# A change to a kernel

A Trainium2 kernel in Tile for eight cores. Each change is traced through the code before it is run; then its result is given, and at the end why.

## The inputs

From the reference program:

~~~python
kernel_name = 'mk_vit_tower_d1_tok_img1024_r4_a7ff59'
~~~

The reference program's inputs, by name, type and shape, before any split over the cores:

~~~text
x: bfloat16 [64, 3, 64, 64]
L0_tok_W1: bfloat16 [768, 256]
L0_tok_b1: bfloat16 [256]
L0_tok_W2: bfloat16 [256, 256]
L0_tok_b2: bfloat16 [256]
L0_attn_B_w: bfloat16 [64, 256]
L0_attn_C_w: bfloat16 [256, 64]
L0_attn_gate_w: bfloat16 [256, 256]
L0_attn_gate_b: bfloat16 [256]
L0_attn_log_decay: bfloat16 [256]
L0_ffn_rW1: bfloat16 [256, 512]
L0_ffn_rb1: bfloat16 [512]
L0_ffn_rW2: bfloat16 [512, 4]
L0_ffn_rb2: bfloat16 [4]
L0_ffn_We1: bfloat16 [4, 256, 1024]
L0_ffn_be1: bfloat16 [4, 1024]
L0_ffn_We2: bfloat16 [4, 1024, 256]
L0_ffn_be2: bfloat16 [4, 256]
~~~

## The kernel

This version passes the check below.

~~~python
import math
from contextlib import ExitStack
import concourse.bass as bass
import concourse.tile as tile
from concourse import mybir
from concourse.libnrt import (
    PhysicalAddress,
    get_dma_mask_from_physical,
    logical_to_physical_core_id,
)
from concourse.masks import make_identity
BF = mybir.dt.bfloat16
F32 = mybir.dt.float32
FR = mybir.dt.float32r
ALU = mybir.AluOpType
ACT = mybir.ActivationFunctionType
ET = mybir.EngineType
AX = mybir.AxisListType
P = 128
E = 4
EPS = 1e-5
def input_shard_spec() -> dict[str, tuple]:
    return {"x": (("core_a", "core_b", "hbm"), None, None, None)}
def kernel(tc: tile.TileContext, ins: dict, outs: list) -> None:
    nc = tc.nc
    out = outs[0]
    with (
        tc.tile_pool(name="w", bufs=1) as wp,
        tc.tile_pool(name="a", bufs=1) as ap,
        tc.tile_pool(name="ps", bufs=1, space=bass.MemoryType.PSUM) as pp,
        tc.manual_schedule(engines={ET.PE, ET.Activation, ET.DVE, ET.Pool, ET.SP}),
        ExitStack() as stack,
    ):
        gath = wp.tile([P, 7, 256], BF, name="gath")
        def open_cc():
            return stack.enter_context(
                tc.collective(replica_groups=[list(range(8))], shared_outs=[gath[:]], sems=1)
            )
        res, cc = _compute(nc, wp, ap, pp, ins, gath, open_cc)
        (recv,) = cc.sems
        rows = out[:, :, :].rearrange("b l d -> (b l) d")
        nc.sync.dma_start(out=rows[0:128, :], in_=res[:])
        for arm in tc.SwitchCoreId([ET.Pool], n=128):
            rank = arm.logical % 8
            root = PhysicalAddress.from_phys(
                logical_to_physical_core_id(arm.logical - rank, arm.node_id_4, trn_type="TRN2")
            )
            if rank == 0:
                total = 0
                for r in range(1, 8):
                    src = logical_to_physical_core_id(arm.logical + r, arm.node_id_4, trn_type="TRN2")
                    total += bin(get_dma_mask_from_physical(src, int(arm) % 128)).count("1")
                cc.wait_entry_barrier(synchronizes=[gath[:]])
                cc.wait_inc(recv, total, acquire=[gath[:]])
            else:
                dst_phys = logical_to_physical_core_id(arm.logical - rank, arm.node_id_4, trn_type="TRN2")
                cc.remote_dma(
                    gath[:, rank - 1, :],
                    res[:],
                    remote_sem=recv,
                    pid=root.pnc,
                    routing_id=root.rid,
                    dma_engine_mask=get_dma_mask_from_physical(int(arm) % 128, dst_phys),
                )
        nc.sync.dma_start(out=rows[128:1024, :].rearrange("(r p) d -> p r d", p=P), in_=gath[:])
def _compute(nc, wp, ap, pp, ins, gath, open_cc):
    x = ins["x"]
    W1, b1, W2, b2 = (ins["L0_tok_" + k] for k in ("W1", "b1", "W2", "b2"))
    Bw, Cw, gw = ins["L0_attn_B_w"], ins["L0_attn_C_w"], ins["L0_attn_gate_w"]
    gb, ld = ins["L0_attn_gate_b"], ins["L0_attn_log_decay"]
    rW1, rb1, rW2, rb2 = (ins["L0_ffn_" + k] for k in ("rW1", "rb1", "rW2", "rb2"))
    We1, be1, We2, be2 = (ins["L0_ffn_" + k] for k in ("We1", "be1", "We2", "be2"))
    pe, dve, act, pool, sp = nc.tensor, nc.vector, nc.scalar, nc.gpsimd, nc.sync
    wz = wp.tile([P, P], BF, name="wz")
    dve.memset(wz[:], 0.0)
    ones = wp.tile([P, P], BF, name="ones")
    dve.memset(ones[:], 1.0)
    be1r = wp.tile([P, P], BF, name="be1r")
    dve.memset(be1r[:], 0.0)
    warm = ap.tile([1, 1], F32, name="warm")
    act.activation(out=warm[:], in_=ones[0:1, 0:1], func=ACT.Silu)
    rw2c = wp.tile([P, 16], BF, name="rw2c")
    rb1c = wp.tile([P, 4], BF, name="rb1c")
    be2r = wp.tile([P, 256], BF, name="be2r")
    act.copy(out=be2r[:], in_=wz[:, 0:1].to_broadcast([P, 256]))
    b2r = wp.tile([P, 257], FR, name="b2r")
    act.copy(out=b2r[:], in_=wz[:, 0:1].to_broadcast([P, 257]))
    onesr = wp.tile([P, P], FR, name="onesr")
    act.copy(out=onesr[:], in_=ones[:])
    identf = wp.tile([P, P], F32, name="identf")
    make_identity(nc, identf[:])
    xv = x[:, :, :, :].flatten().rearrange("(p h f) -> h p f", p=96, h=2)
    xs = [wp.tile([96, 512], BF, name=f"xs{ph}") for ph in range(2)]
    for ph in range(2):
        sp.dma_start(out=xs[ph][:], in_=xv[ph])
    w1s = [wp.tile([P, 3, 256], BF, name=f"w1s{ph}") for ph in range(2)]
    W1v = W1[:, :].rearrange("(c ph p) d -> ph p c d", ph=2, p=P)
    sp.dma_start(out=w1s[0][:], in_=W1v[0])
    sp.dma_start(out=w1s[1][:], in_=W1v[1])
    w2s = wp.tile([P, 2, 256], BF, name="w2s")
    sp.dma_start(out=w2s[:], in_=W2[:, :].rearrange("(k p) d -> p k d", p=P))
    b2s = wp.tile([1, 256], BF, name="b2s")
    pool.dma_start(out=b2s[:], in_=b2[:].unsqueeze(0))
    ldc = wp.tile([P, 2], BF, name="ldc")
    pool.dma_start(out=ldc[:], in_=ld[:].rearrange("(c p) -> p c", p=P))
    b1c = wp.tile([P, 2], BF, name="b1c")
    pool.dma_start(out=b1c[:], in_=b1[:].rearrange("(c p) -> p c", p=P))
    pool.dma_start(out=be1r[0:32, :], in_=be1[:, :].rearrange("e (k p) -> (e k) p", p=P))
    pool.dma_start(out=rb1c[:], in_=rb1[:].rearrange("(n i) -> n i", i=4))
    cs = wp.tile([P, 2, 64], BF, name="cs")
    sp.dma_start(out=cs[:], in_=Cw[:, :].rearrange("(k p) s -> p k s", p=P))
    gws = wp.tile([P, 2, 256], BF, name="gws")
    sp.dma_start(out=gws[:], in_=gw[:, :].rearrange("(k p) d -> p k d", p=P))
    bs = wp.tile([P, 256], BF, name="bs")
    sp.dma_start(out=bs[:], in_=Bw[:, :].unsqueeze(0).to_broadcast([2, 64, 256]))
    gbb = wp.tile([P, 256], BF, name="gbb")
    rw1s = wp.tile([P, 2, 512], BF, name="rw1s")
    sp.dma_start(out=rw1s[:], in_=rW1[:, :].rearrange("(k p) d -> p k d", p=P))
    sp.dma_start(out=gbb[:], in_=gb[:].partition_broadcast(P))
    sp.dma_start(out=rw2c[:], in_=rW2[:, :].rearrange("(n i) e -> n (i e)", i=4))
    rb2b = wp.tile([P, 4], BF, name="rb2b")
    we1s = [wp.tile([P, 2, 1024], BF, name=f"we1_{e}") for e in range(E)]
    we2s = [wp.tile([P, 8, 256], BF, name=f"we2_{e}") for e in range(E)]
    def load_e(t, src, e):
        sp.dma_start(out=t[e][:], in_=src[e].rearrange("(k p) d -> p k d", p=P))
    load_e(we1s, We1, 0)
    sp.dma_start(out=rb2b[:], in_=rb2[:].partition_broadcast(P))
    sp.dma_start(out=be2r[0:4, :], in_=be2[:, :])
    for e in range(1, E):
        load_e(we1s, We1, e)
        load_e(we2s, We2, e - 1)
    load_e(we2s, We2, 3)
    ltf = wp.tile([P, P], F32, name="ltf")
    pool.memset(ltf[:], 0.5)
    pool.affine_select(
        out=ltf[:], in_=ltf[:], compare_op=ALU.is_gt, fill=0.0, base=0,
        pattern=[[1, P]], channel_multiplier=-1,
    )
    pool.affine_select(
        out=ltf[:], in_=ltf[:], compare_op=ALU.is_ge, fill=0.0, base=0,
        pattern=[[-16, 8], [0, 16]], channel_multiplier=1,
    )
    ebase = wp.tile([P, 4], F32, name="ebase")
    pool.memset(ebase[:], math.e)
    mhalf = wp.tile([P, 1], F32, name="mhalf")
    pool.memset(mhalf[:], -0.5)
    lgp = ap.tile([P, 8], F32, name="lgp")
    pool.memset(lgp[:], -3.0e38)
    pw = ap.tile([P, 2, 16], F32, name="pw")
    pool.memset(pw[:], 1.0)
    ident = wp.tile([P, P], BF, name="ident")
    dve.tensor_copy(out=ident[:], in_=identf[:])
    identr = wp.tile([P, P], FR, name="identr")
    ct = ap.tile([P, 256], BF, name="ct")
    dve.memset(ct[:], 0.0)
    dve.memset(gath[:], 0.0)
    def bank(tag, shape, name, dt=F32):
        return pp.tile(shape, dt, tag=tag, bufs=1, name=name)
    def spin(n, cols=128, tag="c1"):
        wps = bank(tag, [P, 512], "wps")
        for _ in range(n):
            pe.matmul(wps[:, 0:cols], lhsT=wz[:, 0:128], rhs=wz[:, 0:cols], start=True, stop=True)
    spin(20)
    xq = ap.tile([96, 2, 4, P], BF, name="xq")
    xT = ap.tile([P, 2, 4, 96], BF, name="xT")
    for ph in range(2):
        for gh in range(2):
            g2 = slice(gh * 2, gh * 2 + 2)
            (act.copy if ph and gh else dve.tensor_copy)(
                out=xq[:, ph, g2].rearrange("r g (p q) -> r g p q", p=8),
                in_=xs[ph][:].rearrange("r (p g q) -> r g p q", p=8, g=4)[:, g2],
            )
    for ph in range(2):
        for gh in range(2):
            xps = bank(("b0", "b1", "a2", "a3")[ph * 2 + gh], [P, 2, 96], "xps", BF)
            for g in range(2):
                pe.transpose(xps[:, g, :], xq[:, ph, gh * 2 + g, :], ident[:96, :96])
            dve.tensor_copy(out=xT[:, ph, gh * 2 : gh * 2 + 2], in_=xps[:])
    xTv = xT[:].rearrange("p h g (b c y) -> p h c b y g", c=3, y=4)
    h = bank("c0", [P, 258], "h")
    act.activation(out=h[:, 0:1], in_=wz[:, 0:1], func=ACT.Copy, bias=math.sqrt(256.0 * EPS))
    bm = ap.tile([1, 1], F32, name="bm")
    bj = ap.tile([1, 256], F32, name="bj")
    act.activation(out=bj[:], in_=b2s[:], func=ACT.Copy, scale=-1.0 / 256, accum_out=bm[:])
    act.activation(out=b2r[0:1, 0:256], in_=b2s[:], func=ACT.Identity, bias=bm[:])
    act.copy(out=b2r[0:1, 256:257], in_=bm[:])
    dve.tensor_scalar(out=identr[:], in0=identf[:], scalar1=16.0, scalar2=None, op0=ALU.mult)
    cwT = ap.tile([P, P], BF, name="cwT")
    dve.memset(cwT[:], 0.0)
    th = ap.tile([P, 2], F32, name="th")
    act.activation(out=th[:], in_=ldc[:], func=ACT.Tanh, scale=0.5)
    wm = ap.tile([P, 2], F32, name="wm")
    wj = ap.tile([P, 2, 256], BF, name="wj")
    for k in range(2):
        dve.tensor_scalar(
            out=wj[:, k], in0=w2s[:, k, :], scalar1=-1.0 / 256, scalar2=0.0, op0=ALU.mult, op1=ALU.add,
            accum_out=wm[:, k : k + 1],
        )
    w2c = wp.tile([P, 2, 257], FR, name="w2c")
    for k in range(2):
        dve.tensor_scalar(
            out=w2c[:, k, 0:256], in0=w2s[:, k, :], scalar1=wm[:, k : k + 1], scalar2=None, op0=ALU.add
        )
    h1T = ap.tile([P, 2, P], FR, name="h1T")
    hps = [bank(f"a{m}", [P, P], f"hps{m}") for m in range(2)]
    for ph in range(2):
        for m in range(2):
            for c in range(3):
                pe.matmul(
                    hps[m][:], lhsT=w1s[ph][:, c, m * P : (m + 1) * P], rhs=xTv[:, ph, c],
                    start=(ph == 0 and c == 0), stop=(ph == 1 and c == 2),
                )
    for m in range(2):
        act.activation(out=h1T[:, m, :], in_=hps[m][:], func=ACT.Silu, bias=b1c[:, m : m + 1])
    hTp = [bank(f"b{m}", [P, P], f"hTp{m}") for m in range(2)]
    pe.matmul(h[:, 1:258], lhsT=onesr[:], rhs=b2r[:], start=True, stop=False)
    for m in range(2):
        pe.matmul(hTp[m][:], lhsT=b2r[:, m * P : (m + 1) * P], rhs=onesr[:], start=True, stop=False)
    cps = bank("a2", [P, P], "cps", BF)
    pe.transpose(cps[:], cs[:].rearrange("p k s -> p (k s)"), ident[:])
    for k in range(2):
        dve.tensor_copy(out=ct[k * 64 : k * 64 + 64, k * P : (k + 1) * P], in_=cps[k * 64 : k * 64 + 64, :])
    def gate_t(c):
        t = bank(("a3", "a0")[c], [P, 256], "gps", BF)
        for k in range(2):
            pe.transpose(t[:, k * P : (k + 1) * P], gws[:, k, c * P : (c + 1) * P], ident[:])
        return t
    mgg = [wp.tile([P, 256], FR, name=f"mgg{c}") for c in range(2)]
    mgb = [wp.tile([P, 256], FR, name=f"mgb{c}") for c in range(2)]
    for c in range(2):
        gps = gate_t(c)
        (act.copy if c else dve.tensor_copy)(out=mgg[c][:], in_=gps[:])
    dec = pw[:, :, 1:2]
    pool.tensor_scalar(out=dec, in0=th[:].unsqueeze(2), scalar1=0.5, scalar2=0.5, op0=ALU.mult, op1=ALU.add)
    pool.tensor_tensor(out=pw[:, :, 2:3], in0=dec, in1=dec, op=ALU.mult)
    pool.tensor_copy(out=w2c[:, :, 256:257], in_=wm[:].unsqueeze(2))
    for w in (2, 4, 8):
        n = min(2 * w, 15) - w
        pool.tensor_tensor(
            out=pw[:, :, w + 1 : w + 1 + n], in0=pw[:, :, 1 : 1 + n],
            in1=pw[:, :, w : w + 1].to_broadcast([P, 2, n]), op=ALU.mult,
        )
    pwt = ap.tile([P, 2, 8, 16], F32, name="pwt")
    pool.tensor_copy(out=pwt[:], in_=pw[:].unsqueeze(2).to_broadcast([P, 2, 8, 16]))
    for c in range(2):
        pe.matmul(h[:, 1:258], lhsT=h1T[:, c, :], rhs=w2c[:, c, :], start=False, stop=(c == 1))
    for m in range(2):
        for c in range(2):
            pe.matmul(
                hTp[m][:], lhsT=w2c[:, c, m * P : (m + 1) * P], rhs=h1T[:, c, :], start=False, stop=(c == 1),
            )
    ve1 = ap.tile([P, 1], F32, name="ve1")
    sqj = ap.tile([P, 258], F32, name="sqj")
    act.activation(
        out=sqj[:, 0:257], in_=h[:, 0:257], func=ACT.Square, scale=1.0 / 16, accum_out=ve1[:]
    )
    hT = ap.tile([P, 2, P], FR, name="hT")
    dve.tensor_copy(out=hT[:, 0], in_=hTp[0][:])
    act.copy(out=hT[:, 1], in_=hTp[1][:])
    mps = [bank(f"a{q + 1}", [P, 256], f"mps{q}") for q in range(2)]
    for q in (0, 1):
        pe.matmul(mps[q][:], lhsT=bs[:, q * P : (q + 1) * P], rhs=ct[:], start=True, stop=True)
    dve.tensor_copy(out=mgb[0][:], in_=mps[0][:])
    act.copy(out=mgb[1][:], in_=mps[1][:])
    rs1 = ap.tile([P, 1], F32, name="rs1")
    pool.tensor_tensor(out=rs1[:], in0=ve1[:], in1=mhalf[:], op=ALU.pow)
    lt = wp.tile([P, P], FR, name="lt")
    rw1r = wp.tile([P, 2, 512], FR, name="rw1r")
    pool.tensor_copy(out=rw1r[:], in_=rw1s[:])
    rb1f = wp.tile([P, 512], FR, name="rb1f")
    rb1b = wp.tile([P, 4, P], BF, name="rb1b")
    rw2b = wp.tile([P, 16, P], BF, name="rw2b")
    def bcast(i, tag):
        t = bank(tag, [P, 8, P], "rw2p", BF)
        for j in range(8):
            pe.transpose(t[:, j], rw2c[:, i * 8 + j : i * 8 + j + 1].to_broadcast([P, P]), ident[:])
        return t
    aps = bank("c1", [P, 256], "aps")
    for c in range(2):
        pe.transpose(aps[:, c * P : (c + 1) * P], pwt[:, c].rearrange("p b l -> p (b l)"), identf[:])
    atab = ap.tile([P, 256], F32, name="atab")
    act.copy(out=atab[:], in_=aps[:])
    act.activation(out=lt[:], in_=ltf[:], func=ACT.Copy, scale=rs1[:])
    bgg = bank("a3", [P, 256], "bgg")
    for c in range(2):
        pe.matmul(bgg[:], lhsT=hT[:, c, :], rhs=mgg[c][:], start=(c == 0), stop=(c == 1))
    bgb = bank("a0", [P, 256], "bgb")
    for c in range(2):
        pe.matmul(bgb[:], lhsT=hT[:, c, :], rhs=mgb[c][:], start=(c == 0), stop=(c == 1))
    hb = ap.tile([P, 257], F32, name="hb")
    act.copy(out=hb[:], in_=h[:, 1:258])
    hmean = hb[:, 256:257]
    bep = bank("b1", [P, P], "bep", BF)
    pe.transpose(bep[:], be1r[:], ident[:])
    be1c = wp.tile([P, 32], BF, name="be1c")
    act.copy(out=be1c[:], in_=bep[:, 0:32])
    rbp = bank("b0", [P, 4, P], "rbp", BF)
    for i in range(4):
        pe.transpose(rbp[:, i], rb1c[:, i : i + 1].to_broadcast([P, P]), ident[:])
    bc0 = bcast(0, "c1")
    v = ap.tile([P, 256], FR, name="v")
    gl = ap.tile([P, 256], F32, name="gl")
    seen = ap.tile([P, 4], F32, name="seen")
    dve.tensor_copy(out=seen[:, 0:1], in_=gbb[:, 0:1])
    dve.tensor_copy(out=seen[:, 1:2], in_=rs1[:])
    dve.scalar_tensor_tensor(
        out=gl[:], in0=bgg[:], scalar=rs1[:], in1=gbb[:], op0=ALU.mult, op1=ALU.add
    )
    halves = [slice(0, P), slice(P, 256)]
    for q in halves:
        dve.tensor_tensor(out=v[:, q], in0=bgb[:, q], in1=atab[:, q], op=ALU.mult)
    dve.tensor_copy(out=rb1b[:], in_=rbp[:])
    cc = open_cc()
    pool.tensor_copy(out=rb1f[:].rearrange("p (n i) -> p i n", i=4), in_=rb1b[:])
    gate = ap.tile([P, 256], F32, name="gate")
    act.activation(out=gate[:], in_=gl[:], func=ACT.Tanh, scale=0.5)
    act.activation(out=warm[:], in_=ones[0:1, 0:1], func=ACT.Gelu)
    hsp = [bank(t, [P, P], "hsp") for t in ("b1", "a0")]
    for i, q in enumerate(halves):
        pe.matmul(hsp[i][:], lhsT=lt[:], rhs=v[:, q], start=True, stop=True)
    dve.tensor_copy(out=seen[:, 2:3], in_=gate[:, 0:1])
    y = ap.tile([P, 256], F32, name="y")
    s2 = ap.tile([P, 2], F32, name="s2")
    for i, q in enumerate(halves):
        dve.scalar_tensor_tensor(
            out=y[:, q], in0=gate[:, q], scalar=1.0, in1=hsp[i][:], op0=ALU.add, op1=ALU.mult,
            accum_out=s2[:, i : i + 1],
        )
    h2x = ap.tile([P, 257], F32, name="h2x")
    h2 = h2x[:, 0:256]
    dve.tensor_tensor(out=h2[:, halves[0]], in0=y[:, halves[0]], in1=hb[:, halves[0]], op=ALU.add)
    negm = ap.tile([P, 1], F32, name="negm")
    dve.tensor_scalar(
        out=negm[:], in0=s2[:, 0:1], scalar1=s2[:, 1:2], scalar2=-1.0 / 256, op0=ALU.add, op1=ALU.mult
    )
    dve.tensor_tensor(out=h2[:, halves[1]], in0=y[:, halves[1]], in1=hb[:, halves[1]], op=ALU.add)
    def sel(k, c0, n):
        return ident[:k, c0 : c0 + n].unsqueeze(2).to_broadcast([k, n, P])
    lps = {}
    for i, tag in enumerate(("a1", "a2", "a3", "a0")):
        lp = bank(tag, [P, 4, P], "lp")
        pe.matmul(lp[:], lhsT=be1r[:], rhs=sel(P, i * 4, 4), start=True, stop=False)
        lps[i] = lp
    bc2 = bank("b0", [P, 8, P], "rw2p", BF)
    def bcast2(js):
        for j in js:
            pe.transpose(bc2[:, j], rw2c[:, 8 + j : 9 + j].to_broadcast([P, P]), ident[:])
    bcast2(range(4))
    x2u = [bank(t, [P, P], "x2u") for t in ("b1", "c0")]
    ve2 = ap.tile([P, 1], F32, name="ve2")
    act.activation(out=h2x[:, 256:257], in_=negm[:], func=ACT.Copy, scale=-1.0, bias=math.sqrt(256.0 * EPS))
    act.activation(out=sqj[:, 0:257], in_=h2x[:], func=ACT.Square, bias=negm[:], accum_out=ve2[:])
    act.copy(out=rw2b[:, 0:8], in_=bc0[:])
    h2c = ap.tile([P, 256], FR, name="h2c")
    for q in halves:
        dve.tensor_scalar(out=h2c[:, q], in0=h2[:, q], scalar1=negm[:], scalar2=None, op0=ALU.add)
    rs2 = ap.tile([P, 1], F32, name="rs2")
    pool.tensor_tensor(out=rs2[:], in0=ve2[:], in1=mhalf[:], op=ALU.pow)
    for c in range(2):
        pe.matmul(x2u[c][:], lhsT=h2c[:, c * P : (c + 1) * P], rhs=identr[:], start=True, stop=True)
    bcast2(range(4, 8))
    x2r = ap.tile([P, 2, P], FR, name="x2r")
    dve.tensor_copy(out=x2r[:, 0], in_=x2u[0][:])
    dve.tensor_copy(out=x2r[:, 1], in_=x2u[1][:])
    act.copy(out=rw2b[:, 8:12], in_=bc2[:, 0:4])
    dg = ap.tile([P, P], FR, name="dg")
    dve.tensor_scalar(out=dg[:], in0=identr[:], scalar1=rs2[:], scalar2=None, op0=ALU.mult)
    dgs = ap.tile([P, P], FR, name="dgs")
    dve.tensor_scalar(
        out=dgs[:], in0=identf[:], scalar1=rs2[:], scalar2=ve2[:], op0=ALU.mult, op1=ALU.mult
    )
    rhp = bank("b1", [P, 512], "rhp")
    pe.matmul(rhp[:], lhsT=x2r[:, 0, :], rhs=rw1r[:, 0, :], start=True, stop=False)
    pe.matmul(rhp[:], lhsT=x2r[:, 1, :], rhs=rw1r[:, 1, :], start=False, stop=False)
    x2p = [bank(t, [P, P], "x2p") for t in ("c1", "c0")]
    for c in range(2):
        pe.matmul(x2p[c][:], lhsT=h2c[:, c * P : (c + 1) * P], rhs=dg[:], start=True, stop=True)
    x2b = ap.tile([P, 2, P], BF, name="x2b")
    dve.tensor_copy(out=x2b[:, 0], in_=x2p[0][:])
    act.copy(out=x2b[:, 1], in_=x2p[1][:])
    dve.tensor_copy(out=rw2b[:, 12:16], in_=bc2[:, 4:8])
    pe.matmul(rhp[:], lhsT=dgs[:], rhs=rb1f[:], start=False, stop=True)
    h2m = ap.tile([P, 256], F32, name="h2m")
    dve.tensor_scalar(out=h2m[:], in0=h2, scalar1=hmean, scalar2=None, op0=ALU.subtract)
    hTe = {}
    def l1(e, b, between=None):
        lp = lps.pop(e * 2 + b)
        for j, c in [(i // 2, i % 2) for i in range(8)] if e + b else [(i % 4, i // 4) for i in range(8)]:
            col = (b * 4 + j) * P
            if between is not None and j == 2 and c == 0:
                between()
            pe.matmul(
                lp[:, j, :], lhsT=we1s[e][:, c, col : col + P], rhs=x2b[:, c, :],
                start=False, stop=(j == 3 and c == 1), skip_group_check=(e >= 2),
            )
        if b == 0:
            t = ap.tile([P, 8, P], BF, tag="hTe", bufs=2, name="hTe")
            hTe[e] = t
        act.activation(out=hTe[e][:, b * 4 : b * 4 + 4, :], in_=lp[:], func=ACT.Gelu)
    def preload(i):
        lp = bank(("a1", "a2", "a3", "a0")[i % 4], [P, 4, P], "lp")
        act.copy(out=lp[:], in_=be1c[:, i * 4 : i * 4 + 4].unsqueeze(2).to_broadcast([P, 4, P]))
        lps[i] = lp
    def l2(e, tag, lo=0, hi=256, between=None):
        yo = bank(tag, [P, hi - lo], "yo")
        for j in range(8):
            if j == 3 and between is not None:
                between()
            pe.matmul(yo[:], lhsT=hTe[e][:, j, :], rhs=we2s[e][:, j, lo:hi], start=(j == 0), stop=(j == 7))
        return yo
    rh = ap.tile([P, 512], F32, name="rh")
    act.activation(out=rh[:], in_=rhp[:], func=ACT.Gelu, scale=rs2[:])
    l1(0, 0)
    l1(0, 1)
    preload(4)
    l1(1, 0)
    preload(5)
    l1(1, 1)
    preload(6)
    preload(7)
    yo0 = l2(0, "b0")
    lgq = ap.tile([P, 4], F32, name="lgq")
    lgj = [ap.tile([P, 4, P], F32, name=f"lgj{e}") for e in range(E)]
    rw2v = rw2b[:].rearrange("p (i e) n -> p e i n", e=4)
    rhv = rh[:].rearrange("p (n i) -> p i n", i=4)
    for e in range(E):
        dve.scalar_tensor_tensor(
            out=lgj[e][:], in0=rhv, scalar=1.0, in1=rw2v[:, e], op0=ALU.mult, op1=ALU.mult,
            accum_out=lgq[:, e : e + 1],
        )
    dve.tensor_tensor(out=lgp[:, 0:4], in0=lgq[:], in1=rb2b[:], op=ALU.add)
    top = ap.tile([P, 8], F32, name="top")
    dve.max(out=top[:], in_=lgp[:])
    dl = ap.tile([P, 4], F32, name="dl")
    dve.tensor_scalar(out=dl[:], in0=lgp[:, 0:4], scalar1=top[:, 0:1], scalar2=None, op0=ALU.subtract)
    ex = ap.tile([P, 4], F32, name="ex")
    pool.tensor_tensor(out=ex[:], in0=ebase[:], in1=dl[:], op=ALU.pow)
    ssum = ap.tile([P, 1], F32, name="ssum")
    dve.tensor_reduce(out=ssum[:], in_=ex[:], axis=AX.X, op=ALU.add)
    rsum = ap.tile([P, 1], F32, name="rsum")
    dve.reciprocal(out=rsum[:], in_=ssum[:])
    cw0 = ap.tile([P, 4], F32, name="cw0")
    dve.scalar_tensor_tensor(
        out=cw0[:], in0=lgp[:, 0:4], scalar=top[:, 1:2], in1=ex[:], op0=ALU.is_ge, op1=ALU.mult
    )
    cw = ap.tile([P, 4], F32, name="cw")
    dve.tensor_scalar(out=cw[:], in0=cw0[:], scalar1=rsum[:], scalar2=None, op0=ALU.mult)
    res = ap.tile([P, 256], BF, name="res")
    def accum(yo, e, prev, out_t, lo=0, hi=256):
        dve.scalar_tensor_tensor(
            out=out_t, in0=yo[:], scalar=cw[:, e : e + 1], in1=prev[:, lo:hi], op0=ALU.mult, op1=ALU.add
        )
    acc = [ap.tile([P, 256], F32, name=f"acc{i}") for i in range(4)]
    l1(2, 0)
    l1(2, 1)
    yo1 = l2(1, "b1")
    l1(3, 0)
    cwp = bank("a1", [4, P], "cwp")
    l1(3, 1, lambda: pe.transpose(cwp[:], cw[:], identf[:]))
    accum(yo0, 0, h2m, acc[0][:])
    dve.tensor_copy(out=cwT[0:4, :], in_=cwp[:])
    accum(yo1, 1, acc[0], acc[1][:])
    bp = bank("a2", [P, 256], "bp")
    yo2 = l2(2, "c0", between=lambda: pe.matmul(bp[:], lhsT=cwT[:], rhs=be2r[:], start=True, stop=True))
    dve.tensor_tensor(out=acc[2][:], in0=bp[:], in1=acc[1][:], op=ALU.add)
    accum(yo2, 2, acc[2], acc[3][:])
    yo3 = l2(3, "b0", 0, 192)
    accum(yo3, 3, acc[3], res[:, 0:192], 0, 192)
    yo4 = l2(3, "c1", 192, 256)
    accum(yo4, 3, acc[3], res[:, 192:256], 192, 256)
    return res, cc
~~~

## The check

Each version is built for the chip and then run in the instruction-level simulator with its race detector on. The run must end, and the outputs must be finite and agree with the reference within bounds. A version can fail by a data race, a semaphore race, a deadlock, NaN or inf, wrong values, a read of memory that it has not written, or a refusal by the build. The simulator fills memory that was never written with NaN and refuses most reads of bytes that still belong to an earlier tile. Tile gives a tile its slot at its first write; tiles of one tag take their slots in the order in which the code first writes them, while other ready work may be reordered; a deadlock over slots is found when the kernel is built.

## Change 1, to the kernel above

~~~diff
--- before.py
+++ after.py
@@ -129,17 +129,9 @@
     for e in range(1, E):
         load_e(we1s, We1, e)
         load_e(we2s, We2, e - 1)
-    load_e(we2s, We2, 3)
-    ltf = wp.tile([P, P], F32, name="ltf")
-    pool.memset(ltf[:], 0.5)
-    pool.affine_select(
-        out=ltf[:], in_=ltf[:], compare_op=ALU.is_gt, fill=0.0, base=0,
-        pattern=[[1, P]], channel_multiplier=-1,
-    )
-    pool.affine_select(
-        out=ltf[:], in_=ltf[:], compare_op=ALU.is_ge, fill=0.0, base=0,
-        pattern=[[-16, 8], [0, 16]], channel_multiplier=1,
-    )
+    last = We2[E - 1].rearrange("(k p) d -> p k d", p=P)
+    for j in (0, 4):
+        sp.dma_start(out=we2s[E - 1][:, j : j + 4], in_=last[:, j : j + 4])
     ebase = wp.tile([P, 4], F32, name="ebase")
     pool.memset(ebase[:], math.e)
     mhalf = wp.tile([P, 1], F32, name="mhalf")
@@ -263,23 +255,35 @@
     dve.tensor_copy(out=mgb[0][:], in_=mps[0][:])
     act.copy(out=mgb[1][:], in_=mps[1][:])
     rs1 = ap.tile([P, 1], F32, name="rs1")
+    ltf = wp.tile([P, P], F32, name="ltf")
+    pool.memset(ltf[:], 0.5)
+    pool.affine_select(
+        out=ltf[:], in_=ltf[:], compare_op=ALU.is_gt, fill=0.0, base=0,
+        pattern=[[1, P]], channel_multiplier=-1,
+    )
+    pool.affine_select(
+        out=ltf[:], in_=ltf[:], compare_op=ALU.is_ge, fill=0.0, base=0,
+        pattern=[[-16, 8], [0, 16]], channel_multiplier=1,
+    )
     pool.tensor_tensor(out=rs1[:], in0=ve1[:], in1=mhalf[:], op=ALU.pow)
     lt = wp.tile([P, P], FR, name="lt")
     rw1r = wp.tile([P, 2, 512], FR, name="rw1r")
-    pool.tensor_copy(out=rw1r[:], in_=rw1s[:])
-    rb1f = wp.tile([P, 512], FR, name="rb1f")
+    for k in range(2):
+        pool.tensor_copy(
+            out=rw1r[:, k].rearrange("p (i n) -> p i n", i=4), in_=rw1s[:, k].rearrange("p (n i) -> p i n", i=4)
+        )
     rb1b = wp.tile([P, 4, P], BF, name="rb1b")
     rw2b = wp.tile([P, 16, P], BF, name="rw2b")
-    def bcast(i, tag):
-        t = bank(tag, [P, 8, P], "rw2p", BF)
-        for j in range(8):
+    def bcast(t, i, js):
+        for j in js:
             pe.transpose(t[:, j], rw2c[:, i * 8 + j : i * 8 + j + 1].to_broadcast([P, P]), ident[:])
-        return t
     aps = bank("c1", [P, 256], "aps")
     for c in range(2):
         pe.transpose(aps[:, c * P : (c + 1) * P], pwt[:, c].rearrange("p b l -> p (b l)"), identf[:])
     atab = ap.tile([P, 256], F32, name="atab")
     act.copy(out=atab[:], in_=aps[:])
+    hb = ap.tile([P, 257], F32, name="hb")
+    act.copy(out=hb[:], in_=h[:, 1:258])
     act.activation(out=lt[:], in_=ltf[:], func=ACT.Copy, scale=rs1[:])
     bgg = bank("a3", [P, 256], "bgg")
     for c in range(2):
@@ -287,17 +291,15 @@
     bgb = bank("a0", [P, 256], "bgb")
     for c in range(2):
         pe.matmul(bgb[:], lhsT=hT[:, c, :], rhs=mgb[c][:], start=(c == 0), stop=(c == 1))
-    hb = ap.tile([P, 257], F32, name="hb")
-    act.copy(out=hb[:], in_=h[:, 1:258])
     hmean = hb[:, 256:257]
     bep = bank("b1", [P, P], "bep", BF)
     pe.transpose(bep[:], be1r[:], ident[:])
     be1c = wp.tile([P, 32], BF, name="be1c")
-    act.copy(out=be1c[:], in_=bep[:, 0:32])
     rbp = bank("b0", [P, 4, P], "rbp", BF)
     for i in range(4):
         pe.transpose(rbp[:, i], rb1c[:, i : i + 1].to_broadcast([P, P]), ident[:])
-    bc0 = bcast(0, "c1")
+    bc0 = bank("c1", [P, 8, P], "rw2p", BF)
+    bcast(bc0, 0, range(5))
     v = ap.tile([P, 256], FR, name="v")
     gl = ap.tile([P, 256], F32, name="gl")
     seen = ap.tile([P, 4], F32, name="seen")
@@ -311,13 +313,14 @@
         dve.tensor_tensor(out=v[:, q], in0=bgb[:, q], in1=atab[:, q], op=ALU.mult)
     dve.tensor_copy(out=rb1b[:], in_=rbp[:])
     cc = open_cc()
-    pool.tensor_copy(out=rb1f[:].rearrange("p (n i) -> p i n", i=4), in_=rb1b[:])
     gate = ap.tile([P, 256], F32, name="gate")
     act.activation(out=gate[:], in_=gl[:], func=ACT.Tanh, scale=0.5)
-    act.activation(out=warm[:], in_=ones[0:1, 0:1], func=ACT.Gelu)
+    act.copy(out=be1c[:], in_=bep[:, 0:32])
     hsp = [bank(t, [P, P], "hsp") for t in ("b1", "a0")]
     for i, q in enumerate(halves):
         pe.matmul(hsp[i][:], lhsT=lt[:], rhs=v[:, q], start=True, stop=True)
+    bcast(bc0, 0, range(5, 8))
+    act.copy(out=rw2b[:, 0:8], in_=bc0[:])
     dve.tensor_copy(out=seen[:, 2:3], in_=gate[:, 0:1])
     y = ap.tile([P, 256], F32, name="y")
     s2 = ap.tile([P, 2], F32, name="s2")
@@ -330,8 +333,11 @@
     h2 = h2x[:, 0:256]
     dve.tensor_tensor(out=h2[:, halves[0]], in0=y[:, halves[0]], in1=hb[:, halves[0]], op=ALU.add)
     negm = ap.tile([P, 1], F32, name="negm")
-    dve.tensor_scalar(
+    pool.tensor_scalar(
         out=negm[:], in0=s2[:, 0:1], scalar1=s2[:, 1:2], scalar2=-1.0 / 256, op0=ALU.add, op1=ALU.mult
+    )
+    pool.tensor_scalar(
+        out=h2x[:, 256:257], in0=negm[:], scalar1=-1.0, scalar2=math.sqrt(256.0 * EPS), op0=ALU.mult, op1=ALU.add
     )
     dve.tensor_tensor(out=h2[:, halves[1]], in0=y[:, halves[1]], in1=hb[:, halves[1]], op=ALU.add)
     def sel(k, c0, n):
@@ -342,44 +348,39 @@
         pe.matmul(lp[:], lhsT=be1r[:], rhs=sel(P, i * 4, 4), start=True, stop=False)
         lps[i] = lp
     bc2 = bank("b0", [P, 8, P], "rw2p", BF)
-    def bcast2(js):
-        for j in js:
-            pe.transpose(bc2[:, j], rw2c[:, 8 + j : 9 + j].to_broadcast([P, P]), ident[:])
-    bcast2(range(4))
+    bcast(bc2, 1, range(4))
     x2u = [bank(t, [P, P], "x2u") for t in ("b1", "c0")]
     ve2 = ap.tile([P, 1], F32, name="ve2")
-    act.activation(out=h2x[:, 256:257], in_=negm[:], func=ACT.Copy, scale=-1.0, bias=math.sqrt(256.0 * EPS))
     act.activation(out=sqj[:, 0:257], in_=h2x[:], func=ACT.Square, bias=negm[:], accum_out=ve2[:])
-    act.copy(out=rw2b[:, 0:8], in_=bc0[:])
+    act.activation(out=warm[:], in_=ones[0:1, 0:1], func=ACT.Gelu)
     h2c = ap.tile([P, 256], FR, name="h2c")
     for q in halves:
         dve.tensor_scalar(out=h2c[:, q], in0=h2[:, q], scalar1=negm[:], scalar2=None, op0=ALU.add)
     rs2 = ap.tile([P, 1], F32, name="rs2")
     pool.tensor_tensor(out=rs2[:], in0=ve2[:], in1=mhalf[:], op=ALU.pow)
     for c in range(2):
-        pe.matmul(x2u[c][:], lhsT=h2c[:, c * P : (c + 1) * P], rhs=identr[:], start=True, stop=True)
-    bcast2(range(4, 8))
+        pe.matmul(x2u[c][:], lhsT=h2c[:, halves[c]], rhs=identr[:], start=True, stop=True)
+    bcast(bc2, 1, range(4, 8))
     x2r = ap.tile([P, 2, P], FR, name="x2r")
-    dve.tensor_copy(out=x2r[:, 0], in_=x2u[0][:])
-    dve.tensor_copy(out=x2r[:, 1], in_=x2u[1][:])
-    act.copy(out=rw2b[:, 8:12], in_=bc2[:, 0:4])
-    dg = ap.tile([P, P], FR, name="dg")
-    dve.tensor_scalar(out=dg[:], in0=identr[:], scalar1=rs2[:], scalar2=None, op0=ALU.mult)
-    dgs = ap.tile([P, P], FR, name="dgs")
-    dve.tensor_scalar(
-        out=dgs[:], in0=identf[:], scalar1=rs2[:], scalar2=ve2[:], op0=ALU.mult, op1=ALU.mult
-    )
+    for c in range(2):
+        dve.tensor_copy(out=x2r[:, c], in_=x2u[c][:])
+    x2s = ap.tile([P, 256], BF, name="x2s")
+    x2b = ap.tile([P, 2, P], BF, name="x2b")
+    x2p = [bank(t, [P, P], "x2p", BF) for t in ("c0", "c1")]
     rhp = bank("b1", [P, 512], "rhp")
     pe.matmul(rhp[:], lhsT=x2r[:, 0, :], rhs=rw1r[:, 0, :], start=True, stop=False)
-    pe.matmul(rhp[:], lhsT=x2r[:, 1, :], rhs=rw1r[:, 1, :], start=False, stop=False)
-    x2p = [bank(t, [P, P], "x2p") for t in ("c1", "c0")]
-    for c in range(2):
-        pe.matmul(x2p[c][:], lhsT=h2c[:, c * P : (c + 1) * P], rhs=dg[:], start=True, stop=True)
-    x2b = ap.tile([P, 2, P], BF, name="x2b")
-    dve.tensor_copy(out=x2b[:, 0], in_=x2p[0][:])
-    act.copy(out=x2b[:, 1], in_=x2p[1][:])
-    dve.tensor_copy(out=rw2b[:, 12:16], in_=bc2[:, 4:8])
-    pe.matmul(rhp[:], lhsT=dgs[:], rhs=rb1f[:], start=False, stop=True)
+    for c, q in enumerate(halves):
+        dve.tensor_scalar(out=x2s[:, q], in0=h2c[:, q], scalar1=rs2[:], scalar2=16.0, op0=ALU.mult, op1=ALU.mult)
+        pe.transpose(x2p[c][:], x2s[:, q], ident[:])
+    for c in range(2):
+        dve.tensor_copy(out=x2b[:, c], in_=x2p[c][:])
+    pe.matmul(rhp[:], lhsT=x2r[:, 1, :], rhs=rw1r[:, 1, :], start=False, stop=True)
+    act.copy(out=rw2b[:, 8:16], in_=bc2[:])
+    rhb = ap.tile([P, 512], F32, name="rhb")
+    dve.scalar_tensor_tensor(
+        out=rhb[:], in0=rhp[:], scalar=rs2[:], in1=rb1b[:].rearrange("p i n -> p (i n)"),
+        op0=ALU.mult, op1=ALU.add,
+    )
     h2m = ap.tile([P, 256], F32, name="h2m")
     dve.tensor_scalar(out=h2m[:], in0=h2, scalar1=hmean, scalar2=None, op0=ALU.subtract)
     hTe = {}
@@ -404,13 +405,13 @@
     def l2(e, tag, lo=0, hi=256, between=None):
         yo = bank(tag, [P, hi - lo], "yo")
         for j in range(8):
-            if j == 3 and between is not None:
-                between()
+            if between is not None:
+                between(j)
             pe.matmul(yo[:], lhsT=hTe[e][:, j, :], rhs=we2s[e][:, j, lo:hi], start=(j == 0), stop=(j == 7))
         return yo
     rh = ap.tile([P, 512], F32, name="rh")
-    act.activation(out=rh[:], in_=rhp[:], func=ACT.Gelu, scale=rs2[:])
     l1(0, 0)
+    act.activation(out=rh[:], in_=rhb[:], func=ACT.Gelu)
     l1(0, 1)
     preload(4)
     l1(1, 0)
@@ -422,7 +423,7 @@
     lgq = ap.tile([P, 4], F32, name="lgq")
     lgj = [ap.tile([P, 4, P], F32, name=f"lgj{e}") for e in range(E)]
     rw2v = rw2b[:].rearrange("p (i e) n -> p e i n", e=4)
-    rhv = rh[:].rearrange("p (n i) -> p i n", i=4)
+    rhv = rh[:].rearrange("p (i n) -> p i n", i=4)
     for e in range(E):
         dve.scalar_tensor_tensor(
             out=lgj[e][:], in0=rhv, scalar=1.0, in1=rw2v[:, e], op0=ALU.mult, op1=ALU.mult,
@@ -455,13 +456,18 @@
     l1(2, 1)
     yo1 = l2(1, "b1")
     l1(3, 0)
+    l1(3, 1)
     cwp = bank("a1", [4, P], "cwp")
-    l1(3, 1, lambda: pe.transpose(cwp[:], cw[:], identf[:]))
     accum(yo0, 0, h2m, acc[0][:])
     dve.tensor_copy(out=cwT[0:4, :], in_=cwp[:])
     accum(yo1, 1, acc[0], acc[1][:])
     bp = bank("a2", [P, 256], "bp")
-    yo2 = l2(2, "c0", between=lambda: pe.matmul(bp[:], lhsT=cwT[:], rhs=be2r[:], start=True, stop=True))
+    def cw_t(j):
+        if j == 2:
+            pe.transpose(cwp[:], cw[:], identf[:])
+        if j == 7:
+            pe.matmul(bp[:], lhsT=cwT[:], rhs=be2r[:], start=True, stop=True)
+    yo2 = l2(2, "c0", between=cw_t)
     dve.tensor_tensor(out=acc[2][:], in0=bp[:], in1=acc[1][:], op=ALU.add)
     accum(yo2, 2, acc[2], acc[3][:])
     yo3 = l2(3, "b0", 0, 192)
~~~

### Trace

**Step 1. Hunks in the diff's order.**
- `we2s[3]` arrives by two DMAs, `[:, 0:4]` and `[:, 4:8]`. `ltf` moves down, to just before the `rs1` pow on Pool.
- `rw1r` is written per `k`, permuted to `(i n)`; `rb1f` is gone. `bcast` takes a tile, a row group and an index range.
- `hb` moves before `lt`. The `be1c` copy moves behind the Tanh. `bc0` (tag c1) is filled in ranges 0-4 and 5-7, and its copy to `rw2b[:, 0:8]` moves earlier.
- `negm` and `h2x[:, 256:257]` move to Pool. The Gelu warm-up follows the Square.
- `dg` and `dgs` go; `x2s` (BF), BF `x2p` in c0/c1 and `rhb` are new. `rw2b[:, 8:16]` is one copy.
- `l2` calls `between(j)` on each trip. `rh` reads `rhb` after `l1(0, 0)`; `rhv` is viewed as `(i n)`.
- The `cwp` transpose (tag a1) moves from inside `l1(3, 1)` into `cw_t`, run by `l2(2, ...)`; the `bp` matmul moves from trip 3 to trip 7.

**Step 2. The DMA split.** With `j` = 0 and 4, slices 0:4 and 4:8 cover all 8 blocks. `l2(3)` reads j = 0..7, all named by those two transfers.

**Step 3. `ltf`.** Does a reader now come first? The memset and both selects precede `act.activation(out=lt[:], in_=ltf[:], ...)` in code, and no reader stands between the old and new places. The Pool data stay on the same partitions.

**Step 4. The permuted router layout.** `rw1r[:, k, i*128+n]` takes `rw1s[:, k, 4n+i]`. For column 0, i=0, n=0 gives source 0; for column 128, i=1, n=0 gives source 1; for column 511, i=3, n=127 gives source 511. `rbp[:, i]` is a transpose of broadcast `rb1c[:, i]`, so `rb1b[p, i, n] = rb1[4n+i]`, which matches. `rhv` `"p (i n) -> p i n"` agrees with `rw2v` `"p e i n"`. Previously `dgs` added `rs2*ve2*rb1`, and the Gelu's scale `rs2` made that `rb1`, because `rs2**2 * ve2 = 1`. Now `rhp*rs2 + rb1b` is the same value. Values agree.

**Step 5. `bc0`, `bep` and the banks.** `bcast(bc0, 0, range(5))` and then `range(5, 8)` write all eight blocks before `act.copy(out=rw2b[:, 0:8], in_=bc0[:])`. Could `hsp[0]` (b1) starve behind `bep`? It needs the `be1c` copy, which sits on ACT after the Tanh. The Tanh needs `gl`, hence `bgg`, `rs1` and `gbb`, none of which depends on `hsp`. No cycle: `y` on DVE needs `hsp`, and the Square needs `h2x`, both later.

**Step 6. Pool work on `negm`.** Operands `s2`, `negm` and `h2x` are all SBUF, so the Trainium skill's ban on GpSimd touching PSUM is respected. Both accumulator columns of `s2` are written first. `h2x[:, 256:257]` is disjoint from DVE's `h2` halves, and the Square reads all 257 columns after the three writers in code. Tile generates the semaphores between engines.

**Step 7. The new `x2` path.** `x2s = h2c*rs2*16`, with `rs2` = 1/sqrt(sum of squares + 256·eps), gives the normalised row as the old `dg = 16*I*rs2` did. The transposes use BF input, BF `ident` and BF output, with an even count of 128. Tag c0: `x2u[1]` is read by the `x2r` copy before `x2p[0]` is written. Tag c1: `bc0` is read by the ACT copy to `rw2b[:, 0:8]`. Tag b1: `rhp` follows `x2u[0]`, read into `x2r[:, 0]`. `rhb` takes only one tensor from PSUM (`rhp`), within the one-PSUM-input rule. On PE, the first `rhp` matmul, two transposes and the last `rhp` matmul each wait only for DVE work earlier in code. The buffers removed (`rb1f`, `dg`, `dgs`) exceed the added `x2s` and `rhb` together, so space does not grow.

**Step 8. `cwp`.** The old code put the transpose inside `l1(3, 1, lambda: pe.transpose(cwp[:], cw[:], identf[:]))`, ahead of the copy. The new order of the trace is:
1. `l1(3, 1)`
2. `cwp = bank("a1", [4, P], "cwp")`
3. `accum(yo0, 0, h2m, acc[0][:])`
4. `dve.tensor_copy(out=cwT[0:4, :], in_=cwp[:])`
5. `accum(yo1, ...)`
6. `l2(2, "c0", between=cw_t)`, where `cw_t(2)` runs `pe.transpose(cwp[:], cw[:], identf[:])`.

Does anything write `cwp` before line 4? `bank` only makes the tile. `cw_t` is defined after line 5 and called only at line 6: trips j = 0 and 1 do nothing, j = 2 writes `cwp`, and j = 7 reads `cwT`. So line 4 reads a tile that no earlier instruction writes. Python's call order decides what is traced; a later closure cannot put its write in front of the copy.

**Step 9. What the copy would find.** Dependencies follow trace order, so the transpose becomes a later write after a read, not the copy's producer. A slot comes at the first write, and that write lies after the copy. The bytes of tag a1 last belonged to `preload(4)`, used by `l1(2, 0)` and read by its Gelu. `cwp` has given them no data, so the copy meets an unwritten tile or an earlier tile's bytes. If the read were let through, `cwT[0:4]` would feed the `bp` matmul with something other than `cw`.

**Step 10. Could it show up as a deadlock?** If the copy were made to wait for a slot while the transpose waits for the copy, a cycle would result. The printed lines do not show how the builder treats a read with no earlier writer. What they do fix is the read before the write itself.

**Step 11. The remaining `cw_t` lines.** `bp` in a2 is written at j = 7 after `cwT`'s copy in code; `acc[2]` reads `bp` after `l2` returns. No second fault there.

**Step 12. Weighing.** Steps 2 to 7 leave the early hunks consistent in order, layout and banks. The fault of step 8 holds on every schedule: the DVE copy of `cwp` comes before its only write. The forecast is a refused read of unwritten memory or of an earlier tile's data; a slot deadlock at build is the less likely form.

Verdict before the run: it reads memory that it has not written, or goes out of bounds (chance of passing: 3 in 100).

### Result

The version failed with a data race.

~~~text
concourse.bass_interp.WorkerRaceCondition: Worker process crashed during simulation: 1 (exit code 1), 2 (exit code 1), 3 (exit code 1), 4 (exit code 1), 5 (exit code 1), 6 (exit code 1), 7 (exit code 1), 8 (exit code 1)
Worker 1 raised bass_rust.PsumBankConflict: PSUM bank conflict (core 0): DVE READ(cwp_573) and the earlier PE WRITE(lp_461) both use PSUM bank 7, partitions 0-31, and nothing orders them: the earlier instruction is PE instruction #265 and engine DVE is only synchronized with PE instructions through #249. Two engines may not access one 2048-byte PSUM bank within the same 32-partition quadrant at the same time, reads included and whether or not their bytes overlap (here partitions 0-127 on PE and 0-3 on DVE): the bank is one single-ported RAM per partition and the hardware does not arbitrate. On [cut]
Prior Instruction I-533 :  PE Matmult out=[dt.float32@lp_461_set+384:[[512, 128], [1, 128]]] in=[dt.bfloat16@x2b_423_set+128:[[256, 128], [1, 128]], dt.bfloat16@we1_2_159_set+1408:[[2048, 128], [1, 128]]] start_tensor_calc=False stop_tensor_calc=True tile_size=(128, 128) tile_position=(0, 0) ldweights=False  update:S[PE_88]+=8 layer=timed_kernel
Current Instruction I-575 : DVE TensorCopy out=[dt.bfloat16@cwT_241_set:[[128, 4], [1, 128]]] in=[dt.float32@cwp_573_set:[[128, 4], [1, 128]]]  update:S[DVE_88]++1 layer=timed_kernel
Prior Instruction Traceback:
File "kernel.py", line 39, in kernel
res, cc = _compute(nc, wp, ap, pp, ins, gath, open_cc)
File "kernel.py", line 455, in _compute
l1(2, 0)
File "kernel.py", line 3
~~~

## Trying a fix

Step 8 found this fault: DVE I-575 copies `cwp` into `cwT` before `cw_t(2)` writes it. With no producer to wait for, DVE knows PE only through #249, while #265, `l1(2, 0)`'s last matmul into `lp_461`, still owns bank 7. The copy must follow the transpose.

~~~diff
--- before.py
+++ after.py
@@ -460,5 +460,4 @@
     cwp = bank("a1", [4, P], "cwp")
     accum(yo0, 0, h2m, acc[0][:])
-    dve.tensor_copy(out=cwT[0:4, :], in_=cwp[:])
     accum(yo1, 1, acc[0], acc[1][:])
     bp = bank("a2", [P, 256], "bp")
@@ -466,4 +465,5 @@
         if j == 2:
             pe.transpose(cwp[:], cw[:], identf[:])
+            dve.tensor_copy(out=cwT[0:4, :], in_=cwp[:])
         if j == 7:
             pe.matmul(bp[:], lhsT=cwT[:], rhs=be2r[:], start=True, stop=True)
~~~

The copy now waits for the transpose, whose slot in a1 waits for the Gelu that read `lp_461`. The `bp` matmul at trip 7 then waits for the copy. DVE reaches the copy after `accum(yo1, ...)`, which needs only `yo1`, issued earlier on PE, so no cycle forms. No tile or space is added. A fault after the old copy could still have been hidden, but the banks b0, c0, c1 and a2 all have earlier readers. Chance of passing: 91 in 100.

The patched version was refused by the build.

~~~text
(Matmult: I-271)Source Kernel "test_kernel:timed_kernel"File "kernel.py",line 208 [INTERNAL_ERROR] [NCC_IXCG864] ISA check failed - Please open a support ticket at https:/issues/new. You may also be able to obtain more information using the 'XLA_IR_DEBUG' and 'XLA_HLO_DEBUG' environment variables.
~~~

### A second try, on top of the first

The first fault is gone from the report: the race is no longer named, and a refusal it likely hid now shows. Line 208, counted from the hunk numbers, is `pe.matmul(h[:, 1:258], lhsT=onesr[:], rhs=b2r[:], start=True, stop=False)`. The message names no broken rule. The change leaves this line as it was, so the printed code does not show what set it off. What is unusual is its shape: a float32r matmul over 257 columns, an odd count, written one fp32 past the start of `h`. Likely the check objects to that count or start. A repair has to give both matmuls into `h` an even count from column 0. Columns 0 to 255 then hold the centred row, 256 the epsilon term and 257 the mean, so the Square still reads 0:257.

~~~diff
--- before.py
+++ after.py
@@ -84,6 +84,6 @@
     be2r = wp.tile([P, 256], BF, name="be2r")
     act.copy(out=be2r[:], in_=wz[:, 0:1].to_broadcast([P, 256]))
-    b2r = wp.tile([P, 257], FR, name="b2r")
-    act.copy(out=b2r[:], in_=wz[:, 0:1].to_broadcast([P, 257]))
+    b2r = wp.tile([P, 258], FR, name="b2r")
+    act.copy(out=b2r[:], in_=wz[:, 0:1].to_broadcast([P, 258]))
     onesr = wp.tile([P, P], FR, name="onesr")
     act.copy(out=onesr[:], in_=ones[:])
@@ -171,10 +171,10 @@
     xTv = xT[:].rearrange("p h g (b c y) -> p h c b y g", c=3, y=4)
     h = bank("c0", [P, 258], "h")
-    act.activation(out=h[:, 0:1], in_=wz[:, 0:1], func=ACT.Copy, bias=math.sqrt(256.0 * EPS))
+    act.activation(out=b2r[0:1, 256:257], in_=wz[0:1, 0:1], func=ACT.Copy, bias=math.sqrt(256.0 * EPS))
     bm = ap.tile([1, 1], F32, name="bm")
     bj = ap.tile([1, 256], F32, name="bj")
     act.activation(out=bj[:], in_=b2s[:], func=ACT.Copy, scale=-1.0 / 256, accum_out=bm[:])
     act.activation(out=b2r[0:1, 0:256], in_=b2s[:], func=ACT.Identity, bias=bm[:])
-    act.copy(out=b2r[0:1, 256:257], in_=bm[:])
+    act.copy(out=b2r[0:1, 257:258], in_=bm[:])
     dve.tensor_scalar(out=identr[:], in0=identf[:], scalar1=16.0, scalar2=None, op0=ALU.mult)
     cwT = ap.tile([P, P], BF, name="cwT")
@@ -189,5 +189,6 @@
             accum_out=wm[:, k : k + 1],
         )
-    w2c = wp.tile([P, 2, 257], FR, name="w2c")
+    w2c = wp.tile([P, 2, 258], FR, name="w2c")
+    dve.tensor_copy(out=w2c[:, :, 256:257], in_=wz[:, 0:2].unsqueeze(2))
     for k in range(2):
         dve.tensor_scalar(
@@ -206,5 +207,5 @@
         act.activation(out=h1T[:, m, :], in_=hps[m][:], func=ACT.Silu, bias=b1c[:, m : m + 1])
     hTp = [bank(f"b{m}", [P, P], f"hTp{m}") for m in range(2)]
-    pe.matmul(h[:, 1:258], lhsT=onesr[:], rhs=b2r[:], start=True, stop=False)
+    pe.matmul(h[:, 0:258], lhsT=onesr[:], rhs=b2r[:], start=True, stop=False)
     for m in range(2):
         pe.matmul(hTp[m][:], lhsT=b2r[:, m * P : (m + 1) * P], rhs=onesr[:], start=True, stop=False)
@@ -226,5 +227,5 @@
     pool.tensor_scalar(out=dec, in0=th[:].unsqueeze(2), scalar1=0.5, scalar2=0.5, op0=ALU.mult, op1=ALU.add)
     pool.tensor_tensor(out=pw[:, :, 2:3], in0=dec, in1=dec, op=ALU.mult)
-    pool.tensor_copy(out=w2c[:, :, 256:257], in_=wm[:].unsqueeze(2))
+    pool.tensor_copy(out=w2c[:, :, 257:258], in_=wm[:].unsqueeze(2))
     for w in (2, 4, 8):
         n = min(2 * w, 15) - w
@@ -236,5 +237,5 @@
     pool.tensor_copy(out=pwt[:], in_=pw[:].unsqueeze(2).to_broadcast([P, 2, 8, 16]))
     for c in range(2):
-        pe.matmul(h[:, 1:258], lhsT=h1T[:, c, :], rhs=w2c[:, c, :], start=False, stop=(c == 1))
+        pe.matmul(h[:, 0:258], lhsT=h1T[:, c, :], rhs=w2c[:, c, :], start=False, stop=(c == 1))
     for m in range(2):
         for c in range(2):
@@ -283,6 +284,6 @@
     atab = ap.tile([P, 256], F32, name="atab")
     act.copy(out=atab[:], in_=aps[:])
-    hb = ap.tile([P, 257], F32, name="hb")
-    act.copy(out=hb[:], in_=h[:, 1:258])
+    hb = ap.tile([P, 258], F32, name="hb")
+    act.copy(out=hb[:], in_=h[:, 0:258])
     act.activation(out=lt[:], in_=ltf[:], func=ACT.Copy, scale=rs1[:])
     bgg = bank("a3", [P, 256], "bgg")
@@ -292,5 +293,5 @@
     for c in range(2):
         pe.matmul(bgb[:], lhsT=hT[:, c, :], rhs=mgb[c][:], start=(c == 0), stop=(c == 1))
-    hmean = hb[:, 256:257]
+    hmean = hb[:, 257:258]
     bep = bank("b1", [P, P], "bep", BF)
     pe.transpose(bep[:], be1r[:], ident[:])
~~~

Both matmuls into `h` now cover 258 columns from the bank's start. Column 256 sums one epsilon root over `onesr` and gains zero from `w2c`, so `ve1` keeps its value up to float32r rounding; column 257 is the mean. `b2r`, each `w2c` slab and `hb` grow by one element. The rule behind the refusal is inferred, and the same line passed before the change, so the cause may lie elsewhere. Chance of passing: 50 in 100.

The patched version passed the check.

The patched version passed, so the race is cured: the copy follows its producer, and the `bp` matmul stays at trip 7. It was not run on a chip. The refusal is gone, but the second try guessed its rule, and which of its edits ended it was not tested alone. It gives up ACT's write of `h[:, 0:1]`; the epsilon term is now rounded to float32r. "Needs only `yo1`": that accumulate also reads `acc[0]` and `cw`. "Both matmuls" are two statements that issue three matmuls. Column 257 holds the negated mean, not the mean: `bm` and `wm` carry the factor -1/256, and `h2m` subtracts it. That the race "likely hid" the refusal is also unsupported: the check builds a version before it runs it, and the change 1 version reached the run.

## Why change 1 failed

The deciding rule, from the message and the Trainium skill's PSUM page, is that two engines may not touch one bank and quadrant unordered. In the first kernel the lambda in `l1(3, 1, lambda: ...)` put the transpose ahead of the same copy, which therefore waited for its producer, and through it for the release of the slot in a1.

A chip would be harmed (not run): the copy reads bytes that are not `cw`, and an overlap raises `PSUM_COLLISION` and mostly returns wrong data.

The second message gives no rule beyond a failed ISA check on the matmul at line 208. The first kernel passed with the same matmul of 257 columns, so the runs do not show that an odd count or a start at column 1 is refused by itself. They show only that the version with 258 columns from column 0, and the epsilon term moved into `b2r`, is accepted.

The trace in hindsight. Steps 8 and 9 found the faulty order, but step 12 drew the wrong consequence: "The forecast is a refused read of unwritten memory or of an earlier tile's data". It assumed the refusal of such bytes would come first, and did not ask which wait holds DVE behind the last users of tag a1.

The printed code answers that. `l1(2, 0)` writes a1 from PE, and the DVE instructions just before the copy depend on `yo0` and `cw`, neither of which comes from those matmuls. Step 9 named the bank's previous tile and `l1(2, 0)`, then stopped short of the engines. Step 12 left a race out of its ranking.

Step 7 also errs, harmlessly, in saying the PE instructions "each wait only for DVE work". The `rhp` matmuls need `rw1r` from Pool, and the transpose into `x2p[1]` needs tag c1 released by the ACT copy of `bc0`, as the same step had said.

The trace foresaw no build refusal. The one that showed after the first try falls on a line that the change had not touched; the patched version passed with that line reshaped, on a guess.

To carry over. When a change moves a PSUM tile's only write into a later callback, check that its reader is still traced after it; if not, the version is faulty whatever else orders the bank. To forecast the report, list the engines that last used that tag's bank and look for a wait ordering the reader after them, since the conflict can be reported before any stale read.
